# A change to a kernel

A Trainium2 kernel in raw Bass. Each change is traced through the code before it is run; then its result is given, and at the end why.

## The inputs

From the reference program:

~~~python
kernel_name = 'mk_flamingo_gated_d1_seqx_r8_a6b4cd'
~~~

The reference program's inputs, by name, type and shape:

~~~text
x: float32 [2, 512, 128]
ctx_1024: float32 [2, 77, 128]
g_xattn: float32 [1]
g_ffn: float32 [1]
L0_xattn_ln_g: float32 [128]
L0_xattn_ln_b: float32 [128]
L0_xattn_cln_g: float32 [128]
L0_xattn_cln_b: float32 [128]
L0_xattn_Wq: float32 [128, 1024]
L0_xattn_Wkv: float32 [128, 128]
L0_xattn_Wo: float32 [1024, 128]
L0_xattn_Wff1: float32 [128, 1024]
L0_xattn_Wff2: float32 [512, 128]
L0_ffn_gate_w: float32 [128, 8]
L0_ffn_gate_b: float32 [8]
L0_ffn_w1: float32 [8, 128, 512]
L0_ffn_w3: float32 [8, 128, 512]
L0_ffn_w2: float32 [8, 512, 128]
~~~

## The kernel

This version passes the check below. Parts that the changes do not touch are left out, as marked.

~~~python
from contextlib import ExitStack
import concourse.bass as bass
from concourse import mybir
ALU = mybir.AluOpType
ACT = mybir.ActivationFunctionType
AX_X = mybir.AxisListType.X
F32 = mybir.dt.float32
F32R = mybir.dt.float32r
BF16 = mybir.dt.bfloat16
U32 = mybir.dt.uint32
I32 = mybir.dt.int32
P = 128
class Steps:
    def __init__(self, engine, semaphore):
        self.engine, self.semaphore, self.count, self.shift = engine, semaphore, 0, 0
    def link(self, instruction):
        self.did(instruction)
        self.wait()
    def did(self, instruction):
        instruction.then_inc(self.semaphore, 1)
        self.count += 1
    def wait(self):
        self.engine.wait_ge(self.semaphore, self.count + self.shift)
    def enter(self, turn, first, per_turn):
        self.begin, self.per_turn = self.count, per_turn
        self.shift = (turn - first) * per_turn
    def leave(self, turns):
        assert self.count - self.begin == self.per_turn, (self.count - self.begin, self.per_turn)
        self.count, self.shift = self.begin + turns * self.per_turn, 0
def gated_block_kernel(nc, x, ctx_in, g_xattn, g_ffn, ln_g, ln_b, cln_g, cln_b, wq, wkv, wo, wff1, wff2,
                       gate_w, gate_b, w1, w3, w2, out):
    B, N, D = x.shape
    J = ctx_in.shape[1]
    INNER = wq.shape[1]
    DH = wkv.shape[1] // 2
    H = INNER // DH
    FF = wff2.shape[0]
    E, _, F = w1.shape
    EPS = 1e-5
    TILES = B * N // P
    PER_BATCH = N // P
    HJ = H * J
    PAIRS = H // 2
    CH = -(-HJ // P)
    LASTC = HJ - (CH - 1) * P
    HEADS = [(0, 6), (6, H - 6), (H - 6, H)]
    TAIL = HEADS[2][0]
    FC = F // P
    CAP = TILES * P
    SLOT_TILES = (2 * B * N - E) // P + E
    SPARE = SLOT_TILES - 2 * B * N // P
    REGION = E * CAP + SPARE * P
    ROW = D + 2
    RETURN = 2 * B * N
    assert D == P and 2 * DH == P and F == 4 * P and FF == 4 * P and max(e - a for a, e in HEADS) * J <= 512 and TILES % 2 == 0
    dispatched = nc.dram_tensor("dispatched", (REGION, ROW), F32, kind="Internal").ap()
    returned = nc.dram_tensor("returned", (RETURN, D), F32, kind="Internal").ap()
    with ExitStack() as ctx:
        def sb(name, shape, dt=F32):
            return ctx.enter_context(nc.sbuf_tensor(name, shape, dt))
        def sem(name):
            return ctx.enter_context(nc.semaphore(name))
        X = sb("X", [P, TILES, D])
        X2 = sb("X2", [P, TILES, D])
        CTX = sb("CTX", [J, B, D])
        CHAT = sb("CHAT", [J, B, D])
        CN = sb("CN", [P, B * J])
        WKV2 = sb("WKV2", [P, 2, 2, DH])
        kdiag = sb("kdiag", [P, B, 2, J])
        VP = P + 2 * J + P
        vpad = sb("vpad", [P, B, VP])
        early = sb("early", [P, 2 * INNER])
        WQ = early[:, 0:INNER]
        WQT = early[:, INNER:2 * INNER].rearrange("p (q d) -> p q d", d=D)
        PT = early[:, 0:CH * P].rearrange("p (q d) -> p q d", d=P)
        PR = sb("PR", [P, 2, HJ])
        F1 = PR[:, 0, 0:2 * FF]
        WO = PR[:, 1, 0:INNER].rearrange("p (q d) -> p q d", d=D)
        back = PR[:, :, :].rearrange("p u c -> p (u c)")[:, 0:TILES * 2 * D].rearrange("p (t c) -> p t c", c=2 * D)
        A_hi = sb("A_hi", [P, B, HJ], F32R)
        A_lo = sb("A_lo", [P, B, HJ], F32R)
        VO = sb("VO", [P, B, CH, D])
        F1_hi = sb("F1_hi", [P, 2 * FF], F32R)
        F1_lo = sb("F1_lo", [P, 2 * FF], F32R)
        F2 = sb("F2", [P, FF // P, D])
        lng = sb("lng", [P, 4])
        gates = sb("gates", [P, 2])
        tg = sb("tg", [P, 2])
        GW = sb("GW", [P, E])
        GB = sb("GB", [P, E])
        half = sb("half", [P, TILES])
        stats = sb("stats", [P, TILES, 6])
        mv = sb("mv", [P, TILES, 2])
        veps = sb("veps", [P, TILES])
        rx = sb("rx", [P, TILES])
        cstats = sb("cstats", [J, B, 6])
        cmv = sb("cmv", [J, B, 2])
# ... lines 98 to 101 left out
        lower_b = sb("lower_b", [P, P], BF16)
        iota_e = sb("iota_e", [P, E], U32)
        base_e = sb("base_e", [1, E])
        dest0 = sb("dest0", [P, 2, 2], U32)
        pair_step = sb("pair_step", [P, 2, 2], U32)
        padrow = sb("padrow", [P, ROW])
        XH = sb("XH", [P, 2, D])
        XN = sb("XN", [P, 2, P])
        xnT_hi = sb("xnT_hi", [P, TILES, P], F32R)
        xnT_lo = sb("xnT_lo", [P, TILES, P], F32R)
        XN_hi = [sb(f"XN_hi{u}", [P, P], F32R) for u in range(2)]
        XN_lo = [sb(f"XN_lo{u}", [P, P], F32R) for u in range(2)]
        nM = sb("nM", [P, 2, H])
        RS = sb("RS", [P, 2, H])
        RI = sb("RI", [P, 2, H])
        SG = sb("SG", [P, 2, F])
        HH = sb("HH", [P, 2, F])
        HT = sb("HT", [P, 2, FC, P])
        st2 = sb("st2", [P, 2, 6])
        mv2 = sb("mv2", [P, 2, 2])
        ve2 = sb("ve2", [P, 2])
        r2 = sb("r2", [P, 2])
        YB = sb("YB", [P, 2, D])
        YT = sb("YT", [P, 2, P])
        rows = sb("rows", [P, 2, 2, ROW])
        LG = sb("LG", [P, 2, E])
        MX = sb("MX", [P, 2, 8])
        IX = sb("IX", [P, 2, 8], U32)
        ntop = sb("ntop", [P, 2])
        e2 = sb("e2", [P, 2, 2])
        esum = sb("esum", [P, 2])
        esinv = sb("esinv", [P, 2])
        pick = sb("pick", [P, 2, 2, E], BF16)
        picked = sb("picked", [P, E], BF16)
        before = sb("before", [P, E], BF16)
        prod = sb("prod", [P, 2, 2, E])
        slot = sb("slot", [P, 2, 2], U32)
        T8u = sb("T8u", [1, E], U32)
        Tn = sb("Tn", [1, E])
        tri = sb("tri", [1, E, E])
        TT = sb("TT", [1, E, E])
        Tend = sb("Tend", [1, E])
        iota_s = sb("iota_s", [1, SLOT_TILES])
        GE = sb("GE", [1, SLOT_TILES, E])
        GT = sb("GT", [1, SLOT_TILES, E])
        es = sb("es", [1, SLOT_TILES])
        ts_ = sb("ts_", [1, SLOT_TILES])
        rowb = sb("rowb", [1, SLOT_TILES])
        expert_of = sb("expert_of", [1, SLOT_TILES], I32)
        row_of = sb("row_of", [1, SLOT_TILES], I32)
        WS = sb("WS", [P, 2, 2 * F])
# ... lines 153 to 155 left out
        RIN = 6
        RT = WS[:, 0, 0:RIN * ROW].rearrange("p (k c) -> p k c", c=ROW)
        YO = WS[:, 1, 0:RIN * D].rearrange("p (k c) -> p k c", c=D)
        XT_hi, XT_lo = XN_hi, XN_lo
        bank = [ctx.enter_context(nc.psum_tensor(f"bank{i}", [P, 512], F32)) for i in range(8)]
        GP, UP, HP, XP, DP = bank[0:2], bank[2:4], bank[4:6], bank[6], bank[7]
        SC, TP, AP, YP = bank[0:3], bank[3:5], bank[5:7], bank[7]
# ... lines 163 to 167 left out
        ld_wq, ld_wo, ld_f1, ld_f2, ld_gw = sem("ld_wq"), sem("ld_wo"), sem("ld_f1"), sem("ld_f2"), sem("ld_gw")
# ... lines 169 to 177 left out
        vo_ready, vo_used = sem("vo_ready"), sem("vo_used")
# ... lines 179 to 183 left out
        fhT_ready, fhT_copied, ff_ready, ff_added = sem("fhT_ready"), sem("fhT_copied"), sem("ff_ready"), sem("ff_added")
        whi_ready, w_split = sem("whi_ready"), sem("w_split")
        xn_held = sem("xn_held")
        scores_ready, nmax_ready, shift_ready, tail_ready, exp_ready = (
            sem("scores_ready"), sem("nmax_ready"), sem("shift_ready"), sem("tail_ready"), sem("exp_ready"))
# ... lines 189 to 194 left out
        picks_ready, rank_ready, slots_ready = sem("picks_ready"), sem("rank_ready"), sem("slots_ready")
        rows_out = sem("rows_out")
# ... lines 197 to 207 left out
        out_v = out.rearrange("b (t p) d -> p (b t) d", p=P)
        PAIR_TURNS = TILES // 2
        def from_(t, k):
            return not isinstance(t, int) or t >= k
        def ahead(t, k):
            return not isinstance(t, int) or t + k < TILES
        def scores_new(i):
            return not isinstance(i, int) or i < PAIR_TURNS
        def attends(i):
            return not isinstance(i, int) or 1 <= i <= PAIR_TURNS
        def routes(i):
            return from_(i, 2)
        def slots_ahead(s, k):
            return not isinstance(s, int) or s + k < SLOT_TILES
        def tile_loop(engine, turn):
            turn(0, 0)
            turn(1, 1)
            with engine.Fori(1, PAIR_TURNS - 1) as i:
                for u in range(2):
                    turn(2 * i + u, u)
            turn(TILES - 2, 0)
            turn(TILES - 1, 1)
        def slot_loop(engine, turn):
            for s in range(RIN):
                turn(s, s, s % 2)
            with engine.Fori(1, (SLOT_TILES - 2) // RIN) as i:
                for k in range(RIN):
                    turn(RIN * i + k, k, k % 2)
            for s in range((SLOT_TILES - 2) // RIN * RIN, SLOT_TILES):
                turn(s, s % RIN, s % 2)
        block = ctx.enter_context(nc.Block())
        @block.sync
        def _(sp):
            sp.dma_start(X[:, :, :], x_v).then_inc(ld_x, 16)
            sp.dma_start(F1, wff1).then_inc(ld_f1, 16)
            sp.dma_start(F2[:, :, :], wff2.rearrange("(q p) d -> p q d", p=P)).then_inc(ld_f2, 16)
            def load_expert(e, u):
                if from_(e, 2):
                    sp.wait_ge(w_split, e - 1)
                sp.dma_start(WS[:, u, 0:F], w1[bass.ds(e, 1)].rearrange("a d f -> d (a f)")).then_inc(ld_ws[u], 16)
                sp.dma_start(WS[:, u, F:2 * F], w3[bass.ds(e, 1)].rearrange("a d f -> d (a f)")).then_inc(ld_ws[u], 16)
            load_expert(0, 0)
            load_expert(1, 1)
            sp.dma_start(WQ, wq).then_inc(ld_wq, 16)
            sp.dma_start(WO, wo.rearrange("(q p) d -> p q d", p=P)).then_inc(ld_wo, 16)
            sp.wait_ge(consts, 1)
            half_r = REGION // P // 2 * P
            for r0, r1 in ((0, half_r), (half_r, REGION)):
                sp.dma_start(dispatched[r0:r1].rearrange("(t p) c -> p t c", p=P),
                             padrow[:, :].unsqueeze(1).to_broadcast([P, (r1 - r0) // P, ROW])).then_inc(regions_blank, 16)
            with sp.Fori(1, E // 2) as i:
                for u in range(2):
                    load_expert(2 * i + u, u)
            for e in range(E):
                sp.dma_start(W2[:, e, :].rearrange("p (q d) -> p q d", d=D),
                             w2[e].rearrange("(q p) d -> p q d", p=P)).then_inc(ld_w2, 16)
            sp.wait_ge(w_split, E)
            sp.wait_ge(tables_ready, 1)
            sp.wait_ge(rows_out, 2 * TILES * 16)
            def load_slots(s, k):
                if from_(s, RIN):
                    sp.wait_ge(yo_out[k], (s // RIN) * 16)
                row = sp.value_load(row_of[0:1, bass.ds(s, 1)], min_val=0, max_val=REGION - P)
                sp.dma_start(RT[:, k, :], dispatched[bass.ds(row, P), :]).then_inc(rt_in[k], 16)
            slot_loop(sp, lambda s, k, u: load_slots(s, k))
            for k in range(RIN):
                sp.wait_ge(yo_out[k], len(range(k, SLOT_TILES, RIN)) * 16)
            sp.dma_start(back, returned.rearrange("(t p k) d -> p t (k d)", p=P, k=2)).then_inc(back_in, 16)
            sp.wait_ge(osum_ready, 1)
            sp.dma_start(out_v, X2[:, :, :]).then_inc(out_done, 16)
            sp.wait_ge(out_done, 16)
        @block.gpsimd
        def _(gp):
            steps = Steps(gp, pool_steps)
            nc.gpsimd.memset(padrow[:, 0:D], 0.0)
            nc.gpsimd.memset(padrow[:, D + 1:ROW], 0.0)
            steps.link(nc.gpsimd.iota(padrow[:, D:D + 1].bitcast(U32), pattern=[[0, 1]], base=RETURN, channel_multiplier=0))
            nc.gpsimd.memset(half[:, :], -0.5).then_inc(consts, 1)
            steps.link(nc.gpsimd.memset(identf[:, :], 0.0))
            nc.gpsimd.affine_select(out=identf[:, :], in_=identf[:, :], compare_op=ALU.not_equal, fill=1.0,
                                    base=0, pattern=[[-1, P]], channel_multiplier=1).then_inc(consts, 1)
            gp.wait_ge(cvar_ready, 1)
            nc.gpsimd.tensor_tensor(rc[:, :], cveps[:, :], half[0:J, 0:B], ALU.pow).then_inc(crs_ready, 1)
            gp.wait_ge(xvar_ready, 1)
            nc.gpsimd.tensor_tensor(rx[:, :], veps[:, :], half[:, :], ALU.pow).then_inc(xrs_ready, 1)
            steps.link(nc.gpsimd.memset(ones_b[:, :], 1.0))
            nc.gpsimd.affine_select(out=lower_b[:, :], in_=ones_b[:, :], compare_op=ALU.is_gt, fill=0.0,
# ... lines 295 to 307 left out
            row_dest = rows[:, :, :, D:D + 1].bitcast(U32).rearrange("p t k a -> p t (k a)")
            nc.gpsimd.tensor_copy(row_dest, dest0[:, :, :]).then_inc(consts, 1)
            def expert_lo(e, u):
                gp.wait_ge(whi_ready, e + 1)
                nc.gpsimd.tensor_tensor(W13_lo[:, bass.ds(e, 1), :].rearrange("p a f -> p (a f)"), WS[:, u, :],
                                        W13_hi[:, bass.ds(e, 1), :].rearrange("p a f -> p (a f)").bitcast(F32),
                                        ALU.subtract).then_inc(w_split, 1)
            tile_loop(gp, expert_lo)
            def normalise(t, u):
                gp.wait_ge(rsum_ready, t + 1)
                v = PR[:, u, :].rearrange("p (h j) -> p h j", j=J)
                nc.gpsimd.tensor_tensor(v, v, RI[:, u, :].unsqueeze(2).to_broadcast([P, H, J]),
                                        ALU.mult).then_inc(probs_ready, 1)
            def rsqrt2(i):
                gp.wait_ge(var2_ready, i + 1)
                nc.gpsimd.tensor_tensor(r2[:, :], ve2[:, :], half[:, 0:2], ALU.pow).then_inc(r2_ready, 1)
            def dispatch(i, n):
                if n == 0:
                    gp.wait_ge(slots_ready, i + 1)
                    gp.wait_ge(row_copied, i + 1)
                    if i >= 1:
                        gp.wait_ge(rows_out, i * 64)
                        steps.link(nc.gpsimd.tensor_tensor(row_dest, row_dest, pair_step[:, :, :], ALU.add))
                    gp.wait_ge(regions_blank, 32)
                for k in range(2):
                    gp.indirect_dma_start(dispatched[:, :], bass.IndirectOffsetOnAxis(slot[:, n, k:k + 1], 0),
                                          rows[:, n, k, :], None).then_inc(rows_out, 16)
            for i in range(PAIR_TURNS + 2):
                if 0 <= i - 2 < PAIR_TURNS:
                    rsqrt2(i - 2)
                if 0 <= i - 3:
                    dispatch(i - 3, 0)
                if 0 <= 2 * i - 1 < TILES:
                    normalise(2 * i - 1, 1)
                if 0 <= i - 3:
                    dispatch(i - 3, 1)
                if 2 * i < TILES:
                    normalise(2 * i, 0)
            for n in range(2):
                dispatch(PAIR_TURNS - 1, n)
            for s in range(SLOT_TILES):
                k = s % RIN
                gp.wait_ge(yo_ready, s + 1)
                gp.indirect_dma_start(returned[:, :], bass.IndirectOffsetOnAxis(RT[:, k, D:D + 1].bitcast(U32), 0),
                                      YO[:, k, :], None, bounds_check=RETURN - 1,
                                      oob_is_err=False).then_inc(yo_out[k], 16)
        @block.scalar
        def _(act):
# ... lines 356 to 367 left out
            act.wait_ge(ld_f1, 16)
            nc.scalar.activation(F1_hi[:, :], F1, ACT.Copy).then_inc(f1hi_ready, 1)
            act.wait_ge(ld_vec, 64)
            def affine_xn(t, u):
                act.wait_ge(xT_ready, t + 1)
                if from_(t, 2):
                    act.wait_ge(xn_split, t - 1)
                nc.scalar.activation(XN[:, u, :], XP[:, 0:P], ACT.Identity, bias=lng[:, 1:2],
                                     scale=lng[:, 0:1]).then_inc(xn_ready, 1)
            affine_xn(0, 0)
            affine_xn(1, 1)
            def keep_xn(t, u):
                act.wait_ge(xn_split, t + 1)
                nc.scalar.activation(xnT_hi[:, t, :], XN_hi[u][:, :].bitcast(F32), ACT.Copy)
                nc.scalar.activation(xnT_lo[:, t, :], XN_lo[u][:, :].bitcast(F32), ACT.Copy).then_inc(xn_kept, 1)
            def copy_hT(t, u):
                act.wait_ge(fhT_ready, t + 1)
                if from_(t, 2):
                    act.wait_ge(ff_ready, t - 1)
                nc.scalar.activation(HT[:, u, :, :].rearrange("p q d -> p (q d)"), HP[u][:, :],
                                     ACT.Copy).then_inc(fhT_copied, 1)
            def ff_turn(t, u):
                if from_(t, 1):
                    copy_hT(t - 1, 1 - u)
                act.wait_ge(fg_ready, t + 1)
                if from_(t, 2):
                    act.wait_ge(fh_ready, t - 1)
                nc.scalar.activation(SG[:, u, :], GP[u][:, :], ACT.Silu).then_inc(fsilu_ready, 1)
                keep_xn(t, u)
                if ahead(t, 2):
                    affine_xn(t + 2, u)
                act.wait_ge(ld_ws[u], (t // 2 + 1) * 32)
                nc.scalar.activation(W13_hi[:, t, :], WS[:, u, :], ACT.Copy).then_inc(whi_ready, 1)
            tile_loop(act, ff_turn)
            copy_hT(TILES - 1, 1)
# ... lines 403 to 405 left out
            for g in range(2):
                act.wait_ge(wqT_ready, g + 1)
                nc.scalar.activation(WQT[:, 4 * g:4 * g + 4, :].rearrange("p q d -> p (q d)"), GP[g][:, :],
                                     ACT.Copy).then_inc(wqT_used, 1)
            for p in range(PAIRS):
                act.wait_ge(a_ready, p + 1)
                nc.scalar.activation(A_hi[:, :, 2 * J * p:2 * J * (p + 1)],
                                     bank[p % 5][:, 0:B * 2 * J].rearrange("p (b c) -> p b c", b=B),
                                     ACT.Copy).then_inc(ahi_ready, 1)
            def hold_xn(t, u, tile=None):
                tile = t if tile is None else tile
                if from_(t, 2):
                    act.wait_ge(scores_ready, 3 * (t - 1))
                nc.scalar.activation(XN_hi[u][:, :], xnT_hi[:, tile, :].bitcast(F32), ACT.Copy)
                nc.scalar.activation(XN_lo[u][:, :], xnT_lo[:, tile, :].bitcast(F32), ACT.Copy).then_inc(xn_held, 1)
            def softmax_exp(t, u):
                act.wait_ge(nmax_ready, t + 1)
                if from_(t, 2):
                    act.wait_ge(tp_ready, 3 * (t - 1))
                for h in range(TAIL, H):
                    last = nc.scalar.activation(PR[:, u, h * J:(h + 1) * J], SC[2][:, (h - TAIL) * J:(h - TAIL + 1) * J],
                                                ACT.Exp, bias=nM[:, u, h:h + 1], accum_out=RS[:, u, h:h + 1])
                last.then_inc(tail_ready, 1)
                act.wait_ge(shift_ready, t + 1)
                v = PR[:, u, 0:TAIL * J]
                nc.scalar.activation(v, v, ACT.Exp).then_inc(exp_ready, 1)
            def copy_probs(t):
                for q in range(3):
                    act.wait_ge(tp_ready, 3 * t + q + 1)
                    if from_(t, 1):
                        act.wait_ge(acc_ready, t)
                    if q < 2:
                        o, i_ = PT[:, 4 * q:4 * q + 4, :].rearrange("p q d -> p (q d)"), TP[q % 2][:, :]
                    else:
                        tp = TP[q % 2]
                        nc.scalar.activation(PT[:, 8, :], tp[:, 0:P], ACT.Copy)
                        o, i_ = PT[0:LASTC, 9, :], tp[0:LASTC, P:2 * P]
                    nc.scalar.activation(o, i_, ACT.Copy).then_inc(tp_copied, 1)
            def pass_yT(i):
                act.wait_ge(yT_ready, i + 1)
                nc.scalar.activation(YT[:, :, :], y_T, ACT.Copy).then_inc(yT_copied, 1)
            def pass_rows(i):
                act.wait_ge(y_ready, i + 1)
                if from_(i, 1):
                    act.wait_ge(rows_out, i * 64)
                for k in range(2):
                    last = nc.scalar.activation(rows[:, :, k, 0:D], YB[:, :, :], ACT.Copy)
                last.then_inc(row_copied, 1)
            def weigh_choices(i):
                act.wait_ge(ntop_ready, i + 1)
                if from_(i, 1):
                    act.wait_ge(slots_ready, i)
                for n in range(2):
                    last = nc.scalar.activation(e2[:, n, :], MX[:, n, 0:2], ACT.Exp, bias=ntop[:, n:n + 1],
                                                accum_out=esum[:, n:n + 1])
                last.then_inc(e2_ready, 1)
            def pair_turn(i):
                if attends(i):
                    copy_probs(2 * i - 2)
                if routes(i):
                    pass_yT(i - 2)
                if scores_new(i):
                    hold_xn(2 * i + 1, 1)
                    softmax_exp(2 * i, 0)
                if routes(i):
                    weigh_choices(i - 2)
                if attends(i):
                    copy_probs(2 * i - 1)
                if scores_new(i):
                    hold_xn(2 * i + 2, 0, (2 * i + 2) % TILES)
                    softmax_exp(2 * i + 1, 1)
                if routes(i):
                    pass_rows(i - 2)
            hold_xn(0, 0)
            hold_xn(1, 1)
            softmax_exp(0, 0)
            for g in range(6):
                act.wait_ge(vo_ready, g + 1)
                b, c = divmod(g, 3)
                n = min(4, CH - 4 * c)
                nc.scalar.activation(VO[:, b, 4 * c:4 * c + n, :].rearrange("p q d -> p (q d)"),
                                     TP[g % 2][:, 0:n * P], ACT.Copy).then_inc(vo_used, 1)
            hold_xn(2, 0)
            softmax_exp(1, 1)
            pair_turn(1)
            with act.Fori(2, PAIR_TURNS) as i:
                pair_turn(i)
            pair_turn(PAIR_TURNS)
            pair_turn(PAIR_TURNS + 1)
            def slot_hi(s, u):
                act.wait_ge(sT_ready, s + 1)
                if from_(s, 2):
                    act.wait_ge(sup_ready, s - 1)
                nc.scalar.activation(XT_hi[u][:, :], XP[:, 0:P], ACT.Copy).then_inc(shi_ready, 1)
            def silu(s, u):
                act.wait_ge(sgate_ready, s + 1)
                if from_(s, 2):
                    act.wait_ge(he_ready, s - 1)
                nc.scalar.activation(SG[:, u, :], GP[u][:, :], ACT.Silu).then_inc(silu_ready, 1)
            def slot_turn(s, k, u):
# ... lines 506 to 508 left out
                nc.scalar.activation(HT[:, u, :, :].rearrange("p q d -> p (q d)"), HP[u][:, :],
                                     ACT.Copy).then_inc(heT_copied, 1)
                if slots_ahead(s, 1):
                    silu(s + 1, 1 - u)
# ... lines 513 to 524 left out
        def _(dve):
# ... lines 526 to 533 left out
            nc.vector.tensor_scalar(veps[:, :], mv[:, :, 1], 1.0 + EPS, EPS * EPS, ALU.mult,
                                    ALU.add).then_inc(xvar_ready, 1)
            dve.wait_ge(ld_ctx, 16)
            for b in range(B):
# ... lines 538 to 541 left out
            steps.link(last)
            nc.vector.tensor_scalar(cveps[:, :], cmv[:, :, 1], EPS, None, ALU.add).then_inc(cvar_ready, 1)
            dve.wait_ge(f1hi_ready, 1)
            nc.vector.tensor_tensor(F1_lo[:, :], F1, F1_hi[:, :].bitcast(F32), ALU.subtract).then_inc(f1_split, 1)
            def xhat(t, u):
                if from_(t, 2):
                    dve.wait_ge(xT_ready, t - 1)
                nc.vector.tensor_scalar(XH[:, u, :], X[:, t, :], mv[:, t, 0:1], rx[:, bass.ds(t, 1)], ALU.subtract,
                                        ALU.mult).then_inc(xh_ready, 1)
            def split_xn(t, u):
                dve.wait_ge(xn_ready, t + 1)
                if from_(t, 2):
                    dve.wait_ge(fu_ready, t - 1)
                    dve.wait_ge(xn_kept, t - 1)
                steps.link(nc.vector.tensor_copy(XN_hi[u][:, :], XN[:, u, :]))
                nc.vector.tensor_tensor(XN_lo[u][:, :], XN[:, u, :], XN_hi[u][:, :].bitcast(F32),
                                        ALU.subtract).then_inc(xn_split, 1)
# ... lines 559 to 568 left out
            def add_ff(t):
                dve.wait_ge(ff_ready, t + 1)
                nc.vector.scalar_tensor_tensor(X[:, t, :], DP[:, 0:D], tg[:, 0:1], X[:, t, :], ALU.mult,
                                               ALU.add).then_inc(ff_added, 1)
            def ff_turn(t, u):
                if ahead(t, 2):
                    xhat(t + 2, u)
                dve.wait_ge(fsilu_ready, t + 1)
                dve.wait_ge(fu_ready, t + 1)
                if from_(t, 2):
                    dve.wait_ge(fhT_ready, t - 1)
                nc.vector.tensor_tensor(HH[:, u, :], SG[:, u, :], UP[u][:, :], ALU.mult).then_inc(fh_ready, 1)
                if ahead(t, 2):
                    split_xn(t + 2, u)
                if from_(t, 1):
                    add_ff(t - 1)
# ... lines 585 to 608 left out
            S4 = [SC[g][:, 0:(e - a) * J].rearrange("p (h j) -> p h j", j=J) for g, (a, e) in enumerate(HEADS)]
            def maxima(t, u):
                for g, (a, b) in enumerate(HEADS):
                    dve.wait_ge(scores_ready, 3 * t + g + 1)
                    last = nc.vector.tensor_reduce(nM[:, u, a:b], S4[g], AX_X, ALU.max, negate=True)
                last.then_inc(nmax_ready, 1)
            def shift(t, u):
                dve.wait_ge(nmax_ready, t + 1)
                if from_(t, 2):
                    dve.wait_ge(tp_ready, 3 * (t - 1))
                for g in range(2):
                    a, b = HEADS[g]
                    last = nc.vector.tensor_tensor(PR[:, u, a * J:b * J].rearrange("p (h j) -> p h j", j=J), S4[g],
                                                   nM[:, u, a:b].unsqueeze(2).to_broadcast([P, b - a, J]), ALU.add)
                last.then_inc(shift_ready, 1)
            def sums(t, u):
                dve.wait_ge(exp_ready, t + 1)
                steps.link(nc.vector.tensor_reduce(RS[:, u, 0:TAIL], PR[:, u, 0:TAIL * J].rearrange("p (h j) -> p h j", j=J),
                                                   AX_X, ALU.add))
                nc.vector.reciprocal(RI[:, u, :], RS[:, u, :]).then_inc(rsum_ready, 1)
            def residual(t, u):
                dve.wait_ge(acc_ready, t + 1)
                nc.vector.scalar_tensor_tensor(X2[:, t, :], AP[u][:, 0:D], tg[:, 0:1], X[:, t, :], ALU.mult,
                                               ALU.add).then_inc(acc_read, 1)
            def variance(i):
                dve.drain()
                for n in range(2):
                    nc.vector.bn_stats(st2[:, n, :], X2[:, bass.ds(2 * i + n, 1), :].rearrange("p a d -> p (a d)"))
                dve.drain()
                for n in range(2):
                    last = nc.vector.bn_aggr(mv2[:, n, :], st2[:, n, :])
                steps.link(last)
                nc.vector.tensor_scalar(ve2[:, :], mv2[:, :, 1], EPS, None, ALU.add).then_inc(var2_ready, 1)
            def normed(i):
                dve.wait_ge(r2_ready, i + 1)
                if from_(i, 1):
                    dve.wait_ge(row_copied, i)
                for n in range(2):
                    last = nc.vector.tensor_scalar(YB[:, n, :], X2[:, bass.ds(2 * i + n, 1), :].rearrange("p a d -> p (a d)"),
                                                   mv2[:, n, 0:1], r2[:, n:n + 1], ALU.subtract, ALU.mult)
                last.then_inc(y_ready, 1)
            def choose(i):
                dve.wait_ge(logits_ready, i + 1)
                nc.vector.tensor_tensor(LG[:, :, :], lg_ps, GB[:, :].unsqueeze(1).to_broadcast([P, 2, E]), ALU.add)
                dve.drain()
                for n in range(2):
                    last = nc.vector.max(MX[:, n, :], LG[:, n, :])
                steps.link(last)
                nc.vector.tensor_scalar(ntop[:, :], MX[:, :, 0], -1.0, None, ALU.mult).then_inc(ntop_ready, 1)
                for n in range(2):
                    last = nc.vector.max_index(IX[:, n, :], MX[:, n, :], LG[:, n, :])
                steps.link(last)
                iota4 = iota_e[:, :].unsqueeze(1).to_broadcast([P, 2, E]).unsqueeze(1).to_broadcast([P, 2, 2, E])
                nc.vector.tensor_tensor(pick[:, :, :, :], iota4, IX[:, :, 0:2].unsqueeze(3).to_broadcast([P, 2, 2, E]),
                                        ALU.is_equal).then_inc(picks_ready, 1)
            def place(i):
                dve.wait_ge(e2_ready, i + 1)
                steps.link(nc.vector.reciprocal(esinv[:, :], esum[:, :]))
                if from_(i, 1):
                    dve.wait_ge(rows_out, i * 64)
                nc.vector.scalar_tensor_tensor(rows[:, :, :, D + 1:D + 2].rearrange("p t k a -> p t (k a)"), e2[:, :, :],
                                               tg[:, 1:2], esinv[:, :].unsqueeze(2).to_broadcast([P, 2, 2]), ALU.mult,
                                               ALU.mult)
                dve.wait_ge(rank_ready, i + 1)
                steps.link(nc.vector.tensor_tensor(prod[:, :, :, :], pick[:, :, :, :],
                                                   rk_ps.unsqueeze(2).to_broadcast([P, 2, 2, E]), ALU.mult))
                with nc.allow_low_precision("slot numbers are whole numbers below 2^24"):
                    nc.vector.tensor_reduce(slot[:, :, :], prod[:, :, :, :], AX_X, ALU.add).then_inc(slots_ready, 1)
            def count_choices():
                with nc.allow_low_precision("counts are whole numbers up to 2 * TILES + CAP / P * E, exact in bf16"):
                    steps.link(nc.vector.tensor_reduce(picked[:, :], pick[:, :, :, :].rearrange("p t k e -> p e t k"),
                                                       mybir.AxisListType.XY, ALU.add))
                    nc.vector.tensor_tensor(before[:, :], before[:, :], picked[:, :], ALU.add).then_inc(before_ready, 1)
            def pair_turn(i):
                if routes(i):
                    residual(2 * i - 3, 1)
                    variance(i - 2)
                if scores_new(i):
                    maxima(2 * i, 0)
                if attends(i):
                    sums(2 * i - 1, 1)
                if scores_new(i):
                    shift(2 * i, 0)
                if routes(i):
                    normed(i - 2)
                    choose(i - 2)
                if attends(i):
                    residual(2 * i - 2, 0)
                if scores_new(i):
                    maxima(2 * i + 1, 1)
                    sums(2 * i, 0)
                    shift(2 * i + 1, 1)
                if routes(i):
                    place(i - 2)
                    if scores_new(i - 1):
                        count_choices()
            pair_turn(0)
            dve.wait_ge(ld_gw, 32)
            dve.wait_ge(consts, 3)
            pair_turn(1)
            with dve.Fori(2, PAIR_TURNS) as i:
                steps.enter(i, 2, 8)
                pair_turn(i)
            steps.leave(PAIR_TURNS - 2)
            pair_turn(PAIR_TURNS)
            pair_turn(PAIR_TURNS + 1)
            with nc.allow_low_precision("counts are whole numbers below 2^24"):
                steps.link(nc.vector.scalar_tensor_tensor(T8u[:, :], ct_ps, float(P - 1), base_e[:, :], ALU.add,
                                                          ALU.subtract))
                steps.link(nc.vector.tensor_scalar(T8u[:, :], T8u[:, :], 7, None, ALU.logical_shift_right))
                steps.link(nc.vector.tensor_copy(Tn[:, :], T8u[:, :]))
                steps.link(nc.vector.tensor_tensor(TT[:, :, :], tri[:, :, :], Tn[:, :].unsqueeze(1).to_broadcast([1, E, E]), ALU.mult))
                steps.link(nc.vector.tensor_reduce(Tend[:, :], TT[:, :, :], AX_X, ALU.add))
                steps.link(nc.vector.tensor_tensor(GE[:, :, :], iota_s[:, :].unsqueeze(2).to_broadcast([1, SLOT_TILES, E]),
                                                   Tend[:, :].unsqueeze(1).to_broadcast([1, SLOT_TILES, E]), ALU.is_ge))
                steps.link(nc.vector.tensor_reduce(es[:, :], GE[:, :, :], AX_X, ALU.add))
                steps.link(nc.vector.tensor_tensor(GT[:, :, :], GE[:, :, :], Tn[:, :].unsqueeze(1).to_broadcast([1, SLOT_TILES, E]), ALU.mult))
                steps.link(nc.vector.tensor_reduce(ts_[:, :], GT[:, :, :], AX_X, ALU.add))
# ... lines 727 to 729 left out
                nc.vector.scalar_tensor_tensor(row_of[:, :], es[:, :], float(CAP), rowb[:, :], ALU.mult,
                                               ALU.add).then_inc(tables_ready, 1)
            def slot_lo(s, u):
                dve.wait_ge(shi_ready, s + 1)
                nc.vector.tensor_tensor(XT_lo[u][:, :], XP[:, 0:P], XT_hi[u][:, :].bitcast(F32),
                                        ALU.subtract).then_inc(s_split, 1)
            def gate_up(s, u):
                dve.wait_ge(silu_ready, s + 1)
                dve.wait_ge(sup_ready, s + 1)
                if from_(s, 2):
                    dve.wait_ge(heT_ready, s - 1)
                nc.vector.tensor_tensor(HH[:, u, :], SG[:, u, :], UP[u][:, :], ALU.mult).then_inc(he_ready, 1)
            def slot_turn(s, k, u):
                if slots_ahead(s, 1):
                    gate_up(s + 1, 1 - u)
                if slots_ahead(s, 2):
                    slot_lo(s + 2, u)
# ... lines 747 to 751 left out
            steps.link(nc.vector.tensor_tensor(X2[:, :, :], X2[:, :, :], back[:, :, 0:D], ALU.add))
            nc.vector.tensor_tensor(X2[:, :, :], X2[:, :, :], back[:, :, D:2 * D], ALU.add).then_inc(osum_ready, 1)
        @block.tensor
        def _(pe):
            def mm3(o, l_hi, l_lo, r_hi, r_lo):
                nc.tensor.matmul(o, l_hi, r_hi, start=True, stop=False)
                nc.tensor.matmul(o, l_lo, r_hi, start=False, stop=False)
                return nc.tensor.matmul(o, l_hi, r_lo, start=False, stop=True)
            pe.wait_ge(consts, 2)
            def transpose_xhat(t, u):
                pe.wait_ge(xh_ready, t + 1)
                if from_(t, 1):
                    pe.wait_ge(xn_ready, t)
                nc.tensor.transpose(XP[:, 0:P], XH[:, u, :], identf[:, :]).then_inc(xT_ready, 1)
            def transpose_h(t, u):
                pe.wait_ge(fh_ready, t + 1)
                if from_(t, 2):
                    pe.wait_ge(fhT_copied, t - 1)
                for c in range(FC):
                    last = nc.tensor.transpose(HP[u][:, c * P:(c + 1) * P], HH[:, u, c * P:(c + 1) * P], identf[:, :])
                last.then_inc(fhT_ready, 1)
            def down(t, u):
                pe.wait_ge(fhT_copied, t + 1)
                if from_(t, 1):
                    pe.wait_ge(ff_added, t)
                for c in range(FC):
                    last = nc.tensor.matmul(DP[:, 0:D], HT[:, u, c, :], F2[:, c, :], start=c == 0, stop=c == FC - 1)
                last.then_inc(ff_ready, 1)
            def ff_turn(t, u):
                if from_(t, 1):
                    transpose_h(t - 1, 1 - u)
                pe.wait_ge(xn_split, t + 1)
                if from_(t, 2):
                    pe.wait_ge(fh_ready, t - 1)
                mm3(GP[u][:, :], XN_hi[u][:, :], XN_lo[u][:, :], F1_hi[:, FF:2 * FF], F1_lo[:, FF:2 * FF]).then_inc(fg_ready, 1)
                mm3(UP[u][:, :], XN_hi[u][:, :], XN_lo[u][:, :], F1_hi[:, 0:FF], F1_lo[:, 0:FF]).then_inc(fu_ready, 1)
                if ahead(t, 2):
                    transpose_xhat(t + 2, u)
                if from_(t, 1):
                    down(t - 1, 1 - u)
# ... lines 792 to 816 left out
            for p in range(PAIRS):
                if p >= 5:
                    pe.wait_ge(a_used, p - 4)
                nc.tensor.matmul(bank[p % 5][:, 0:B * 2 * J], WQT[:, p, :], kdiag[:, :, :, :].rearrange("p b c j -> p (b c j)"),
                                 start=True, stop=True).then_inc(a_ready, 1)
            def scores(t, u, b):
                pe.wait_ge(xn_held, t + 1)
                for g, (a, e) in enumerate(HEADS):
                    if from_(t, 1):
                        if g == 0:
                            pe.wait_ge(shift_ready, t)
                        if g == 2:
                            pe.wait_ge(tail_ready, t)
                    n = (e - a) * J
                    hi = A_hi[:, bass.ds(b, 1), a * J:e * J].rearrange("p a c -> p (a c)")
                    lo = A_lo[:, bass.ds(b, 1), a * J:e * J].rearrange("p a c -> p (a c)")
                    mm3(SC[g][:, 0:n], XN_hi[u][:, :], XN_lo[u][:, :], hi, lo).then_inc(scores_ready, 1)
            def attend(t, u, b, i=None):
                for q in range(3):
                    if q == 0:
# ... lines 837 to 861 left out
            def transpose_y(i):
                pe.wait_ge(y_ready, i + 1)
                if from_(i, 1):
                    pe.wait_ge(slots_ready, i)
                for n in range(2):
                    last = nc.tensor.transpose(y_T[:, n, :], YB[:, n, :], identf[:, :])
                last.then_inc(yT_ready, 1)
            def logits(i):
                pe.wait_ge(yT_copied, i + 1)
                for n in range(2):
                    last = nc.tensor.matmul(lg_ps[:, n, :], YT[:, n, :], GW[:, :], start=True, stop=True)
                last.then_inc(logits_ready, 1)
            def ranks(i):
# ... lines 875 to 888 left out
                last.then_inc(rank_ready, 1)
            def pair_turn(i):
                if scores_new(i):
                    scores(2 * i, 0, 2 * i // PER_BATCH)
                if attends(i):
                    attend(2 * i - 2, 0, (2 * i - 2) // PER_BATCH, i - 2 if routes(i) else None)
                elif routes(i):
                    transpose_y(i - 2)
                    logits(i - 2)
                if scores_new(i):
                    scores(2 * i + 1, 1, 2 * i // PER_BATCH)
                if routes(i):
                    ranks(i - 2)
                if attends(i):
                    attend(2 * i - 1, 1, (2 * i - 2) // PER_BATCH)
            pe.wait_ge(a_used, PAIRS)
            scores(0, 0, 0)
            pe.wait_ge(ld_wo, 16)
            for g in range(6):
                b, c4 = divmod(g, 3)
                if g >= 2:
                    pe.wait_ge(vo_used, g - 1)
                for c in range(4 * c4, min(4 * c4 + 4, CH)):
                    crossed = [p for p in range(PAIRS) if 0 < P + P * c - 2 * J * p < P + 2 * J]
                    for p in crossed:
                        at = P + P * c - 2 * J * p
                        last = nc.tensor.matmul(TP[g % 2][:, (c - 4 * c4) * P:(c - 4 * c4 + 1) * P],
                                                vpad[:, b, at:at + P], WO[:, p, :],
                                                start=p == crossed[0], stop=p == crossed[-1])
                last.then_inc(vo_ready, 1)
            scores(1, 1, 0)
            pe.wait_ge(vo_used, 6)
            pe.wait_ge(ld_gw, 32)
            pe.wait_ge(consts, 3)
            pair_turn(1)
            with pe.Fori(2, PAIR_TURNS) as i:
                pair_turn(i)
            pair_turn(PAIR_TURNS)
            pair_turn(PAIR_TURNS + 1)
            pe.wait_ge(tables_ready, 1)
            pe.wait_ge(w_split, E)
            pe.wait_ge(ld_w2, E * 16)
            def transpose_slots(s, k, u):
                pe.wait_ge(rt_in[k], (s // RIN + 1) * 16)
                if from_(s, 1):
                    pe.wait_ge(s_split, s)
                nc.tensor.transpose(XP[:, 0:P], RT[:, k, 0:D], identf[:, :]).then_inc(sT_ready, 1)
            def slot_expert(s):
                return pe.value_load(expert_of[0:1, bass.ds(s, 1)], min_val=0, max_val=E - 1)
            def slot_gate_up(s, u, e):
                pe.wait_ge(s_split, s + 1)
                if from_(s, 2):
                    pe.wait_ge(he_ready, s - 1)
                for n, (o, done) in enumerate(((GP, sgate_ready), (UP, sup_ready))):
                    cs = slice(n * F, (n + 1) * F)
                    mm3(o[u][:, :], XT_hi[u][:, :], XT_lo[u][:, :],
                        W13_hi[:, bass.ds(e, 1), cs].rearrange("p a f -> p (a f)"),
                        W13_lo[:, bass.ds(e, 1), cs].rearrange("p a f -> p (a f)")).then_inc(done, 1)
            held = [None]
            def slot_turn(s, k, u):
# ... lines 949 to 972 left out
_INS = ['x', 'ctx_1024', 'g_xattn', 'g_ffn', 'L0_xattn_ln_g', 'L0_xattn_ln_b', 'L0_xattn_cln_g', 'L0_xattn_cln_b',
        'L0_xattn_Wq', 'L0_xattn_Wkv', 'L0_xattn_Wo', 'L0_xattn_Wff1', 'L0_xattn_Wff2', 'L0_ffn_gate_w',
        'L0_ffn_gate_b', 'L0_ffn_w1', 'L0_ffn_w3', 'L0_ffn_w2']
_OUTS = [((2, 512, 128), 'float32')]
def kernel(**inputs):
# ... lines 978 to 983 left out
    for name in _INS:
        a = _np.ascontiguousarray(inputs[name])
        arrays[f"in_{name}_dram"] = a
        args.append(nc.dram_tensor(f"in_{name}_dram", a.shape, _mybir.dt.from_np(a.dtype), kind="ExternalInput").ap())
    for i, (shape, dtype) in enumerate(_OUTS):
        dt = _mybir.dt.from_np(_np.dtype(dtype))
        args.append(nc.dram_tensor(f"out_{i}_dram", shape, dt, kind="ExternalOutput").ap())
# ... lines 991 to 994 left out
~~~

## The check

Each version is built for the chip and then run in the instruction-level simulator with its race detector on. The run must end, and the outputs must be finite and agree with the reference within bounds. A version can fail by a data race, a semaphore race, a deadlock, NaN or inf, wrong values, a read of memory that it has not written, or a refusal by the build. The simulator fills memory that was never written with NaN and refuses most reads of bytes that still belong to an earlier tile.

## Change 1, to the kernel above

~~~diff
--- before.py
+++ after.py
@@ -75,7 +75,6 @@
         PT = early[:, 0:CH * P].rearrange("p (q d) -> p q d", d=P)
         PR = sb("PR", [P, 2, HJ])
         F1 = PR[:, 0, 0:2 * FF]
-        WO = PR[:, 1, 0:INNER].rearrange("p (q d) -> p q d", d=D)
         back = PR[:, :, :].rearrange("p u c -> p (u c)")[:, 0:TILES * 2 * D].rearrange("p (t c) -> p t c", c=2 * D)
         A_hi = sb("A_hi", [P, B, HJ], F32R)
         A_lo = sb("A_lo", [P, B, HJ], F32R)
@@ -117,6 +116,7 @@
         SG = sb("SG", [P, 2, F])
         HH = sb("HH", [P, 2, F])
         HT = sb("HT", [P, 2, FC, P])
+        WO = HT[:, :, :, :].rearrange("p u q d -> p (u q) d")
         st2 = sb("st2", [P, 2, 6])
         mv2 = sb("mv2", [P, 2, 2])
         ve2 = sb("ve2", [P, 2])
@@ -124,6 +124,7 @@
         YB = sb("YB", [P, 2, D])
         YT = sb("YT", [P, 2, P])
         rows = sb("rows", [P, 2, 2, ROW])
+        last_rows = HH[:, :, :].rearrange("p u f -> p (u f)")[:, 0:4 * ROW].rearrange("p (t k c) -> p t k c", t=2, k=2)
         LG = sb("LG", [P, 2, E])
         MX = sb("MX", [P, 2, 8])
         IX = sb("IX", [P, 2, 8], U32)
@@ -136,6 +137,7 @@
         before = sb("before", [P, E], BF16)
         prod = sb("prod", [P, 2, 2, E])
         slot = sb("slot", [P, 2, 2], U32)
+        last_slot = sb("last_slot", [P, 2, 2], U32)
         T8u = sb("T8u", [1, E], U32)
         Tn = sb("Tn", [1, E])
         tri = sb("tri", [1, E, E])
@@ -217,6 +219,14 @@
             return not isinstance(i, int) or 1 <= i <= PAIR_TURNS
         def routes(i):
             return from_(i, 2)
+        def is_last(i):
+            return isinstance(i, int) and i == PAIR_TURNS - 1
+        def rows_of(i):
+            return last_rows if is_last(i) else rows
+        def slot_of(i):
+            return last_slot if is_last(i) else slot
+        def reuses_rows(i):
+            return from_(i, 1) and not is_last(i)
         def slots_ahead(s, k):
             return not isinstance(s, int) or s + k < SLOT_TILES
         def tile_loop(engine, turn):
@@ -249,7 +259,6 @@
             load_expert(0, 0)
             load_expert(1, 1)
             sp.dma_start(WQ, wq).then_inc(ld_wq, 16)
-            sp.dma_start(WO, wo.rearrange("(q p) d -> p q d", p=P)).then_inc(ld_wo, 16)
             sp.wait_ge(consts, 1)
             half_r = REGION // P // 2 * P
             for r0, r1 in ((0, half_r), (half_r, REGION)):
@@ -261,6 +270,8 @@
             for e in range(E):
                 sp.dma_start(W2[:, e, :].rearrange("p (q d) -> p q d", d=D),
                              w2[e].rearrange("(q p) d -> p q d", p=P)).then_inc(ld_w2, 16)
+            sp.wait_ge(ff_ready, TILES)
+            sp.dma_start(WO, wo.rearrange("(q p) d -> p q d", p=P)).then_inc(ld_wo, 16)
             sp.wait_ge(w_split, E)
             sp.wait_ge(tables_ready, 1)
             sp.wait_ge(rows_out, 2 * TILES * 16)
@@ -325,19 +336,25 @@
                 if n == 0:
                     gp.wait_ge(slots_ready, i + 1)
                     gp.wait_ge(row_copied, i + 1)
-                    if i >= 1:
+                    if reuses_rows(i):
                         gp.wait_ge(rows_out, i * 64)
                         steps.link(nc.gpsimd.tensor_tensor(row_dest, row_dest, pair_step[:, :, :], ALU.add))
                     gp.wait_ge(regions_blank, 32)
                 for k in range(2):
-                    gp.indirect_dma_start(dispatched[:, :], bass.IndirectOffsetOnAxis(slot[:, n, k:k + 1], 0),
-                                          rows[:, n, k, :], None).then_inc(rows_out, 16)
+                    gp.indirect_dma_start(dispatched[:, :], bass.IndirectOffsetOnAxis(slot_of(i)[:, n, k:k + 1], 0),
+                                          rows_of(i)[:, n, k, :], None).then_inc(rows_out, 16)
             for i in range(PAIR_TURNS + 2):
                 if 0 <= i - 2 < PAIR_TURNS:
                     rsqrt2(i - 2)
+                if i == PAIR_TURNS + 1:
+                    steps.link(nc.gpsimd.iota(last_rows[:, :, :, D:D + 1].bitcast(U32).rearrange("p t k a -> p t (k a)"),
+                                              pattern=[[2 * P, 2], [1, 2]], base=(PAIR_TURNS - 1) * 4 * P,
+                                              channel_multiplier=2))
+                if 0 <= 2 * i - 1 < TILES and i == PAIR_TURNS:
+                    normalise(2 * i - 1, 1)
                 if 0 <= i - 3:
                     dispatch(i - 3, 0)
-                if 0 <= 2 * i - 1 < TILES:
+                if 0 <= 2 * i - 1 < TILES and i < PAIR_TURNS:
                     normalise(2 * i - 1, 1)
                 if 0 <= i - 3:
                     dispatch(i - 3, 1)
@@ -446,10 +463,10 @@
                 nc.scalar.activation(YT[:, :, :], y_T, ACT.Copy).then_inc(yT_copied, 1)
             def pass_rows(i):
                 act.wait_ge(y_ready, i + 1)
-                if from_(i, 1):
+                if reuses_rows(i):
                     act.wait_ge(rows_out, i * 64)
                 for k in range(2):
-                    last = nc.scalar.activation(rows[:, :, k, 0:D], YB[:, :, :], ACT.Copy)
+                    last = nc.scalar.activation(rows_of(i)[:, :, k, 0:D], YB[:, :, :], ACT.Copy)
                 last.then_inc(row_copied, 1)
             def weigh_choices(i):
                 act.wait_ge(ntop_ready, i + 1)
@@ -479,12 +496,6 @@
             hold_xn(0, 0)
             hold_xn(1, 1)
             softmax_exp(0, 0)
-            for g in range(6):
-                act.wait_ge(vo_ready, g + 1)
-                b, c = divmod(g, 3)
-                n = min(4, CH - 4 * c)
-                nc.scalar.activation(VO[:, b, 4 * c:4 * c + n, :].rearrange("p q d -> p (q d)"),
-                                     TP[g % 2][:, 0:n * P], ACT.Copy).then_inc(vo_used, 1)
             hold_xn(2, 0)
             softmax_exp(1, 1)
             pair_turn(1)
@@ -664,16 +675,16 @@
             def place(i):
                 dve.wait_ge(e2_ready, i + 1)
                 steps.link(nc.vector.reciprocal(esinv[:, :], esum[:, :]))
-                if from_(i, 1):
+                if reuses_rows(i):
                     dve.wait_ge(rows_out, i * 64)
-                nc.vector.scalar_tensor_tensor(rows[:, :, :, D + 1:D + 2].rearrange("p t k a -> p t (k a)"), e2[:, :, :],
+                nc.vector.scalar_tensor_tensor(rows_of(i)[:, :, :, D + 1:D + 2].rearrange("p t k a -> p t (k a)"), e2[:, :, :],
                                                tg[:, 1:2], esinv[:, :].unsqueeze(2).to_broadcast([P, 2, 2]), ALU.mult,
                                                ALU.mult)
                 dve.wait_ge(rank_ready, i + 1)
                 steps.link(nc.vector.tensor_tensor(prod[:, :, :, :], pick[:, :, :, :],
                                                    rk_ps.unsqueeze(2).to_broadcast([P, 2, 2, E]), ALU.mult))
                 with nc.allow_low_precision("slot numbers are whole numbers below 2^24"):
-                    nc.vector.tensor_reduce(slot[:, :, :], prod[:, :, :, :], AX_X, ALU.add).then_inc(slots_ready, 1)
+                    nc.vector.tensor_reduce(slot_of(i)[:, :, :], prod[:, :, :, :], AX_X, ALU.add).then_inc(slots_ready, 1)
             def count_choices():
                 with nc.allow_low_precision("counts are whole numbers up to 2 * TILES + CAP / P * E, exact in bf16"):
                     steps.link(nc.vector.tensor_reduce(picked[:, :], pick[:, :, :, :].rearrange("p t k e -> p e t k"),
@@ -685,12 +696,13 @@
                     variance(i - 2)
                 if scores_new(i):
                     maxima(2 * i, 0)
+                if routes(i):
+                    normed(i - 2)
                 if attends(i):
                     sums(2 * i - 1, 1)
                 if scores_new(i):
                     shift(2 * i, 0)
                 if routes(i):
-                    normed(i - 2)
                     choose(i - 2)
                 if attends(i):
                     residual(2 * i - 2, 0)
@@ -702,7 +714,21 @@
                     place(i - 2)
                     if scores_new(i - 1):
                         count_choices()
-            pair_turn(0)
+            maxima(0, 0)
+            shift(0, 0)
+            def copy_vo(g):
+                dve.wait_ge(vo_ready, g + 1)
+                b, c = divmod(g, 3)
+                n = min(4, CH - 4 * c)
+                nc.vector.tensor_copy(VO[:, b, 4 * c:4 * c + n, :].rearrange("p q d -> p (q d)"),
+                                      TP[g % 2][:, 0:n * P]).then_inc(vo_used, 1)
+            copy_vo(0)
+            copy_vo(1)
+            maxima(1, 1)
+            sums(0, 0)
+            shift(1, 1)
+            for g in range(2, 6):
+                copy_vo(g)
             dve.wait_ge(ld_gw, 32)
             dve.wait_ge(consts, 3)
             pair_turn(1)
@@ -905,6 +931,8 @@
             scores(0, 0, 0)
             pe.wait_ge(ld_wo, 16)
             for g in range(6):
+                if g == 2:
+                    scores(1, 1, 0)
                 b, c4 = divmod(g, 3)
                 if g >= 2:
                     pe.wait_ge(vo_used, g - 1)
@@ -916,7 +944,6 @@
                                                 vpad[:, b, at:at + P], WO[:, p, :],
                                                 start=p == crossed[0], stop=p == crossed[-1])
                 last.then_inc(vo_ready, 1)
-            scores(1, 1, 0)
             pe.wait_ge(vo_used, 6)
             pe.wait_ge(ld_gw, 32)
             pe.wait_ge(consts, 3)
~~~

### Trace

1. Hunks in order.
- `WO` leaves `PR[:, 1, ...]` and becomes a view of `HT`.
- `last_rows` is a view of the first 4*ROW words of `HH`; `last_slot` is new, 16 bytes per partition.
- Helpers `is_last`, `rows_of`, `slot_of`, `reuses_rows`.
- SP issues the `WO` load after the W2 loads, behind `ff_ready >= TILES`.
- Pool: dispatch of pair 3 uses the new buffers without the `rows_out` wait; an `iota` fills its destination column; `normalise(7)` moves ahead of `dispatch(1, 0)`.
- ACT: `pass_rows` picks its buffer and loses one wait; six VO copies leave.
- DVE: `place` picks buffers; `normed` moves before `sums(2i-1)`; `pair_turn(0)` is written out with six `copy_vo`.
- PE: `scores(1, 1, 0)` moves between vo groups 1 and 2.

2. Sizes. The output gives B=2, N=512, D=128, so TILES=8 and PAIR_TURNS=4. The two WQT copies of four pairs match PAIRS=8, INNER=1024. `HT` is 2*4*128 = 1024 words, so `WO` is [P, 8, 128], exactly the old shape. `last_rows` needs 4*130 = 520 of HH's 1024 words. Growth is 16 bytes, so no space sum is needed.

3. Does the WO load overwrite a live HT? `down` reads HT and ends with `last.then_inc(ff_ready, 1)`; the eighth increment follows `down(7)`, which waited `fhT_copied >= 8`. Both the last write and the last read precede the DMA. The next HT writer is the ACT copy in the slot phase. Its first HT write feeds a slot tile that PE starts only after its vo groups and `tables_ready`; the exact wait lies in lines left out. The ACT `silu(0)` chain through `sgate_ready` already places PE past those groups, since PE matmuls complete in order.

4. Can SP's new wait stall the forward phase? All eight `load_expert` calls are issued before it, and they need `w_split` up to 6, coming from Pool's `expert_lo` in the same phase. PE's `down` needs only HT, F2 and `ff_added`. Nothing in reaching ff_ready=8 uses `ld_wo`. PE later waits `ld_wo >= 16` before its first WO read. No cycle.

5. Start of attention. DVE: maxima(0), shift(0), copy_vo(0), copy_vo(1), maxima(1), sums(0), shift(1), copy_vo(2..5). PE: scores(0), vo 0 in bank 3, vo 1 in bank 4, scores(1), vo 2..5. PE scores(1) waits `shift_ready >= 1`, already met by DVE, and `tail_ready >= 1`, from ACT after `nmax_ready >= 1`. Vo 2 waits `vo_used >= 1`, vo 3 waits 2: both met before maxima(1). Vo 4 waits 3 and vo 5 waits 4, met by copy_vo(2) and (3). copy_vo(g) waits `vo_ready >= g+1`. sums(0) needs exp_ready 1, which ACT gives after shift_ready 1. The chain ends.

6. Banks there. Could PE overwrite scores or TP still being read? SC[0], SC[1] are rewritten after shift(0); SC[2] after ACT's tail, itself after maxima(0). Banks 3 and 4 are rewritten only after the matching copy. At the end PE waits `vo_used >= 6` before attention writes TP or reads VO. Both VO copy operands are F32, legal for VectorE with one PSUM input.

7. PR half 1 was protected as WO by the late scores(1). Now shift(1) and ACT's tail write it while vo 2..5 still run. WO is no longer there, so no read of old bytes remains. `F1` in half 0 keeps its former position relative to shift(0).

8. `normed(i-2)` moved up. It waits `r2_ready >= i-1` and `row_copied >= i-2`. Middle trip i=3: Pool reaches rsqrt2(1) after normalise(4), which needs rsum_ready 5, given by sums(4) in DVE turn 2. row_copied 1 comes from ACT pass_rows(0) in turn 2, needing y_ready 1 and rows_out 0. First trip i=2: row_copied >= 0, and Pool passes normalise(2), fed in turn 1. Turn 4: r2_ready 3 comes before Pool's normalise(7), so sums(7) being later creates no circle; row_copied 2 needs rows_out 64, from dispatch(0) in Pool turn 3.

9. Data around that move. mv2 and ve2 are settled by `steps.link(last)` in variance. Could YB still be read? place(i-3) waited e2_ready, behind ntop, logits and the YB transpose; row_copied covers ACT. The link count per loop turn stays 1+2+2+2+1 = 8, matching `steps.enter(i, 2, 8)`.

10. Pool order at i=4: rsqrt2(2), normalise(7), dispatch(1,0), dispatch(1,1). normalise(7) needs rsum_ready 8; sums(7) needs exp_ready 8 from ACT turn 3, none of which needs dispatch(1). DVE place(2) and ACT pass_rows(2), waiting rows_out 128, come after sums(7) and after ACT's softmax_exp(7). This closes.

11. Pool i=5: rsqrt2(3) needs var2_ready 4, so DVE must leave place(2), fed by dispatch(1), and residual(7) needs attend(7), fed by normalise(7). Attend is partly left out, but its probabilities are available. Then iota, dispatch(2), dispatch(3). ACT pass_rows(3) needs normed(3), fed by r2_ready 4, already given.

12. Are the iota's values right? `returned` is read as `(t p k)`, so the row is 256t + 2p + k. With t = 6+n that is 1536 + 256n + 2p + k. The code has base 3*4*128 = 1536, pattern [[256,2],[1,2]], multiplier 2: equal, at most 2047. Output is a U32 view with the form already used for `row_dest`. Skipping pair_step for pair 3 leaves nothing stale, as rows is no longer read.

13. Who fills last_rows? Columns 0:D by ACT, D by iota, D+1 by DVE: disjoint words. HH was last read by transpose_h(7); var2_ready 4 and y_ready 4 come from DVE long after PE passed it, since DVE has waited on later PE results. Dispatch(3) waits slots_ready 4 and row_copied 4, and the iota is linked. last_slot is written by place(3) before slots_ready 4. Every engine selects with a Python int: 5-2=3 in the unrolled turn; the Fori reaches only pairs 0 and 1.

14. Does the removed rows_out wait expose anything? Dispatches 2 and 3 may now overlap, but their source buffers and indices differ and their targets are different slots. No wait at 192 remains that mixed increments could meet. SP waits `2 * TILES * 16` = 256, the full total of 16 DMAs. Every gate_up write to HH follows rt_in, hence that wait, so last_rows is fully read. The destination, `slot` and esum waits for pairs 1 and 2 remain.

15. Weighing: no fault found. The riskiest new access is last_rows inside HH, closed by `sp.wait_ge(rows_out, 2 * TILES * 16)` for the later overwrite; next is WO in HT, closed by `sp.wait_ge(ff_ready, TILES)`. The unprinted lines leave a small risk of another use of HT or HH. The forecast is that the version should pass.

Verdict before the run: it passes the check (chance of passing: 88 in 100).

### Result

The version passed the check.

## Why change 1 passed

A near version failed with a data race:

~~~text
RaceCondition: Single-core race (core 0)
WRITE(PR) without proper synchronization with prior op READ(PR) which is PE instruction #173, but this WRITE is only synchronized with PE instructions through #172.
Prior Instruction I-2220 :  PE Matmult wait:S[vo_used]>=1 out=[dt.float32@bank3_set:[[512, 128], [1, 128]]] in=[dt.float32@PR_set+2000:[[2464, 128], [1, 128]], dt.float32@vpad_set+228:[[820, 128], [1, 128]]] start_tensor_calc=True stop_tensor_calc=False tile_size=(128, 128) tile_position=(0, 0) 
[cut]
~~~

From that version to this one:

~~~diff
--- before.py
+++ after.py
@@ -76,5 +76,4 @@
         PR = sb("PR", [P, 2, HJ])
         F1 = PR[:, 0, 0:2 * FF]
-        WO = PR[:, 1, 0:INNER].rearrange("p (q d) -> p q d", d=D)
         back = PR[:, :, :].rearrange("p u c -> p (u c)")[:, 0:TILES * 2 * D].rearrange("p (t c) -> p t c", c=2 * D)
         A_hi = sb("A_hi", [P, B, HJ], F32R)
@@ -118,4 +117,5 @@
         HH = sb("HH", [P, 2, F])
         HT = sb("HT", [P, 2, FC, P])
+        WO = HT[:, :, :, :].rearrange("p u q d -> p (u q) d")
         st2 = sb("st2", [P, 2, 6])
         mv2 = sb("mv2", [P, 2, 2])
@@ -260,5 +260,4 @@
             load_expert(1, 1)
             sp.dma_start(WQ, wq).then_inc(ld_wq, 16)
-            sp.dma_start(WO, wo.rearrange("(q p) d -> p q d", p=P)).then_inc(ld_wo, 16)
             sp.wait_ge(consts, 1)
             half_r = REGION // P // 2 * P
@@ -272,4 +271,6 @@
                 sp.dma_start(W2[:, e, :].rearrange("p (q d) -> p q d", d=D),
                              w2[e].rearrange("(q p) d -> p q d", p=P)).then_inc(ld_w2, 16)
+            sp.wait_ge(ff_ready, TILES)
+            sp.dma_start(WO, wo.rearrange("(q p) d -> p q d", p=P)).then_inc(ld_wo, 16)
             sp.wait_ge(w_split, E)
             sp.wait_ge(tables_ready, 1)
~~~

The easiest break is the early `scores(1, 1, 0)`, now issued at `g == 2`. It lets DVE's `shift(1, 1)` and ACT's tail exponentials write half 1 of `PR` while PE still runs groups 2 to 5, which read `WO`. The old kernel issued those scores after all six groups. This version keeps the write harmless with `WO = HT[:, :, :, :].rearrange("p u q d -> p (u q) d")`.

The near version kept `WO = PR[:, 1, 0:INNER]`. Its message fits group 2: `wait:S[vo_used]>=1`, bank 3. The `PR` row is 2464 = 2 * 1232 words, so offset 2000 is 1232 + 6*128, which is `WO[:, 6]`; `vpad` offset 228 is 128 + 1024 - 154*6. The writer is not named; it is likely `shift(1, 1)` or ACT's tail. Its knowledge of PE ends at #172, likely the last matmul of `scores(1, 1, 0)`.

The move into `HT` has its own guard: `sp.wait_ge(ff_ready, TILES)` holds the load until the last `down` has read `HT`; what happens without it is not run. The deciding rule, from the code and message: a semaphore set by scores says nothing about matmuls issued after them.

The trace in hindsight. Step 7 decided it: it names the late scores as the old protection of `PR` half 1 and finds no `WO` left there; step 3 closes the new home in `HT`. Step 9 has one slip that does not matter: `steps.link(last)` in `variance` settles `mv2` only; `ve2` is written after it and goes to Pool through `var2_ready`. The recounts hold: 8 links per turn, rows up to 2047, `rows_out` 256.

Steps 3 and 13 rest partly on left-out lines, for the last `down(7)` and `transpose_h(7)` and the first slot-phase write of `HT`; step 11 rests on the partly hidden `attend`. The pass settles, for the simulator, the doubt about another use of `HT` or `HH` and the circles weighed in steps 8, 10 and 11. It settles nothing about the chip.

To carry over. When a producer is issued earlier on an engine, check every buffer its consumers write against that engine's reads now issued after it; where an alias moves to a new buffer, check that its load waits for that buffer's last reader.
